# A change to a kernel

A Trainium2 kernel in raw Bass. Each change is traced through the code before it is run; then its result is given, and at the end why.

## The kernel

This version passes the check below. Parts that the changes do not touch are left out, as marked.

~~~python
from contextlib import ExitStack
import numpy as np
import concourse.bass as bass
from concourse import mybir
# ... lines 5 to 10 stand in the diff
P = 128
EPS = 1e-5
BIG = 2.0 ** 100
SLOPE = 0.2
TINY = 1e-16
class Step:
    def __init__(self, k, u, unroll, total):
        self.k, self.u, self.unroll, self.total = k, u, unroll, total
    def back(self, d):
        return Step(self.k, self.u - d, self.unroll, self.total)
    @property
    def n(self):
        return self.k * self.unroll + self.u
    def real(self):
        return not isinstance(self.k, int) or 0 <= self.n < self.total
    def first(self, count):
        return isinstance(self.k, int) and self.n < count
    def slot(self, ring):
# ... lines 29 to 45 stand in the diff
    E, RBF = edge_attr_64.shape
    NH0 = 8
    HD0 = H // NH0
    _, NH1, HD1 = a_l.shape
    HE = HD1 + 1
    NT = -(-N // P)
    NLAST = N - (NT - 1) * P
    COLS = 16
    NBLK = -(-E // (P * COLS))
    CC = NBLK * COLS
    REST = E - (NBLK - 1) * P * COLS
    RP, RR = REST // COLS, REST % COLS
    QUADS = CC // 4
    GJ = 2
    GE = GJ * P
    NG = (E + NT * (GE - 1)) // GE
    NG = -(-NG // 4) * 4
    NS = NG * GE
    MINUSED = -(-E // GE)
    REC = H + 4
    KVX = 3 * H
    ROW1 = NH1 * HE + NH1
# ... lines 68 to 70 left out
    kvx_dram = nc.dram_tensor("node_kvx", [N, KVX], F32, kind="Internal").ap()
    row1_dram = nc.dram_tensor("node_row1", [N, ROW1], F32, kind="Internal").ap()
    with ExitStack() as ctx:
        def sb(name, shape, dt=F32):
            return ctx.enter_context(nc.sbuf_tensor(name, shape, dt))
        def sem(name):
            return ctx.enter_context(nc.semaphore(name))
# ... lines 78 to 90 left out
        bqkv = sb("bqkv", [P, KVX])
# ... lines 92 to 97 left out
        gate_bc = sb("gate_bc", [P, 1])
# ... lines 99 to 107 left out
        acc0 = work[:, 0:NT * H].rearrange("p (t n) -> p t n", t=NT)
        acc1 = work[:, NT * H:NT * (H + NH1 * HE)].rearrange("p (t n) -> p t n", t=NT)
        hl = sb("hl", [P, NT, NH1])
        hrmax = sb("hrmax", [P, NT, NH1])
        mrun = sb("mrun", [P, NT, NH1])
# ... lines 113 to 116 left out
        tot_i = sb("tot_i", [P, NT], I32)
        nch = sb("nch", [P, NT])
        gend = sb("gend", [P, NT])
        off = sb("off", [P, NT])
# ... lines 121 to 127 stand in the diff
        at = [0]
        def carve(n):
            v = arena[:, at[0]:at[0] + n]
# ... lines 131 to 137 stand in the diff
        rbfT = carve(2 * 2 * P).rearrange("p (s c e) -> p s c e", s=2, c=2)
        hidT = carve(2 * 4 * 2 * P).rearrange("p (s m h e) -> p s m h e", s=2, m=2, h=2)
        recA = carve(4 * 4 * REC).rearrange("p (s c n) -> p s c n", s=4, c=4)
        src_i = carve(CC).bitcast(I32)
        dst_i = carve(CC).bitcast(I32)
# ... lines 143 to 148 left out
        recB = carve(8 * GJ * REC).rearrange("p (s c n) -> p s c n", s=8, c=GJ)
        kvx_g = carve(4 * GJ * KVX).rearrange("p (s c n) -> p s c n", s=4, c=GJ)
        prod = carve(GJ * H).rearrange("p (c n) -> p c n", c=GJ)
        msgP = carve(2 * GJ * H).rearrange("p (s c n) -> p s c n", s=2, c=GJ)
        msgA = carve(2 * GJ * H).rearrange("p (s c n) -> p s c n", s=2, c=GJ)
# ... lines 154 to 161 left out
        row1_g = carve(8 * GJ * ROW1).rearrange("p (s c n) -> p s c n", s=8, c=GJ)
        msg1 = carve(2 * GJ * NH1 * HE).rearrange("p (s c n) -> p s c n", s=2, c=GJ)
# ... lines 164 to 174 left out
        sc = sb("sc", [P, 2, GJ, NH0])
        smax = sb("smax", [P, GJ])
        pe_ = sb("pe_", [P, 2, GJ, NH0])
        psum_ = sb("psum_", [P, GJ])
        prec = sb("prec", [P, GJ])
        attn = sb("attn", [P, GJ, NH0])
# ... lines 181 to 187 stand in the diff
        es = sb("es", [P, GJ, NH1])
        em = sb("em", [P, 2, GJ, NH1])
        ew = sb("ew", [P, 2, GJ, NH1])
        ps = ctx.enter_context(nc.psum_tensor("ps", [P, 8, 512], F32))
        tr = (ps[:, 0, 0:2 * P], ps[:, 7, 0:2 * P])
        S = {}
        def s(name):
            if name not in S:
                S[name] = sem(name)
            return S[name]
# ... lines 198 to 203 stand in the diff
        def _(sp):
            def chunks(w):
                return w.rearrange("(c p) n -> p c n", p=P)
# ... lines 207 to 221 left out
            for i, v in enumerate((bk, bv, bq)):
                sp.dma_start(bqkv[:, i * H:(i + 1) * H], row_bc(v, H)).then_inc(s("w_in"), 16)
# ... lines 224 to 231 left out
            with nc.allow_non_contiguous_dma(reason="256 values, once"):
                sp.dma_start(b1_sb[:, :], b1.rearrange("(c p) -> p c", p=P)).then_inc(s("w_in"), 16)
            sp.dma_start(gate_bc[:, :], row_bc(gate, 1)).then_inc(s("w_in"), 16)
            def store_kvx(st):
                i = st.n
# ... lines 237 to 245 stand in the diff
            sp.wait_ge(s("zg_ready"), 1)
            def zero_group(st):
                g = sp.value_load(zg_i[0:1, bass.ds(st.n, 1)], min_val=0, max_val=NG + NT - 1)
# ... lines 249 to 256 stand in the diff
                    sp.wait_ge(s("rbf_used"), 4 * st.n - 4)
                sp.dma_start(rbf[:, st.slot(2), :, :],
                             edge_attr_64[bass.ds(st.n * (P * COLS), P * COLS), :].rearrange(
                                 "(p j) n -> p j n", j=COLS)).then_inc(s(f"rbf_in{st.slot(2)}"), 16)
            run(sp, NBLK - 1, 2, 0, load_rbf)
# ... lines 262 to 269 left out
            for r in range(4):
                sp.wait_ge(s(f"scattered{r}"), 16 * 4 * (QUADS // 4))
            def load_rec(st):
                if not st.first(8):
                    sp.wait_ge(s("rec_used"), st.n - 7)
# ... lines 275 to 278 left out
            def store_row1(st):
                i = st.n
                sp.wait_ge(s("hr_ready"), i + 1)
                rows = NLAST if isinstance(i, int) and i == NT - 1 else P
# ... lines 283 to 285 left out
            def store_out(st):
                i = st.n
                sp.wait_ge(s("out_ready"), i + 1)
                rows = NLAST if isinstance(i, int) and i == NT - 1 else P
                sp.dma_start(out[bass.ds(i * P, rows), :], outb[0:rows, st.slot(2), :]).then_inc(
# ... lines 291 to 295 left out
        def _(pool):
# ... lines 297 to 301 left out
                      allow_small_or_imprecise_dtypes=True).then_inc(s("iota"), 1)
            pool.iota(row_no[:, :], [[0, 1]], base=1, channel_multiplier=1,
                      allow_small_or_imprecise_dtypes=True).then_inc(s("iota"), 1)
# ... lines 305 to 310 stand in the diff
            def residual(st):
                i = st.n
                pool.wait_ge(s("h_ready"), i + 1)
                alone(pool)
                pool.tensor_tensor(xs[:, bass.ds(i, 1), :].rearrange("p a n -> p (a n)"),
                                   xs[:, bass.ds(i, 1), :].rearrange("p a n -> p (a n)"),
                                   hq[:, bass.ds(i, 1), :].rearrange("p a n -> p (a n)"), ALU.add).then_inc(
                                       s("xh"), 1)
                pool.wait_ge(s("xh"), i + 1)
                alone(pool)
                pool.tensor_tensor(xs[:, bass.ds(i, 1), :].rearrange("p a n -> p (a n)"),
                                   xs[:, bass.ds(i, 1), :].rearrange("p a n -> p (a n)"),
                                   bo_bc[:, :], ALU.add).then_inc(s("xhb"), 1)
# ... lines 324 to 345 stand in the diff
                        rec_dram[:, :], bass.IndirectOffsetOnAxis(ap=idxA[:, st.slot(4), c:c + 1], axis=0),
                        recA[:, st.slot(4), c, :], None, bounds_check=NS - 1, oob_is_err=False).then_inc(
                            s(f"scattered{st.slot(4)}"), 16)
            run(pool, QUADS, 4, 2, scatter)
            pool.memset(acc0[:, :, :], 0.0).then_inc(s("acc_zero"), 1)
# ... lines 351 to 358 stand in the diff
                pool.wait_ge(s("idxB_ready"), st.n + 1)
                if not st.first(4):
                    pool.wait_ge(s("rec_used"), st.n - 3)
                    pool.wait_ge(s("msgA_ready"), st.n - 3)
                alone(pool)
                for j in range(GJ):
                    pool.indirect_dma_start(
                        kvx_g[:, st.slot(4), j, :], None, kvx_dram[:, :],
                        bass.IndirectOffsetOnAxis(ap=idxB[:, st.slot(4), j:j + 1], axis=0)).then_inc(
                            s(f"kvx_in{st.slot(4)}"), 16)
            run(pool, NG, 8, 0, gather0)
            pool.wait_ge(s("acc0_done"), NG)
            for r in range(2):
# ... lines 372 to 374 left out
                pool.memset(v.rearrange("p (h d) -> p h d", d=HE)[:, :, HD1:HE], 1.0).then_inc(s("row1_one"), 1)
            def products(st):
# ... lines 377 to 380 left out
                heads = row1[:, r, 0:NH1 * HE].rearrange("p (h d) -> p h d", d=HE)[:, :, 0:HD1]
# ... lines 382 to 407 left out
        def _(act):
# ... lines 409 to 411 left out
            def relu_h(st):
                i = st.n
                act.activation(hq[:, bass.ds(i, 1), :].rearrange("p a n -> p (a n)"),
                               xs[:, bass.ds(i, 1), :].rearrange("p a n -> p (a n)"), ACT.Relu,
                               bias=nmr[:, bass.ds(i, 1)], scale=rstd[:, bass.ds(i, 1)]).then_inc(s("h_ready"), 1)
# ... lines 417 to 425 left out
            run(act, NT, 2, 0, lambda st: copy_xnT(st) if st.real() else None)
            act.wait_ge(s("pos_ready"), 1)
            def mlp(st):
                if st.real():
# ... lines 430 to 435 stand in the diff
                    if not st.first(2):
                        act.wait_ge(s("row_mm"), 2 * st.n - 2)
                    for m in range(2):
# ... lines 439 to 445 stand in the diff
                for j in range(GJ):
                    act.activation(away[:, r, j, :], iota1[:, :], ACT.Abs, bias=srcB[:, st.slot(4), j:j + 1],
                                   scale=-1.0).then_inc(away_ready, 1)
# ... lines 449 to 451 left out
                act.activation(oneh[:, r8, :, :], away[:, r, :, :], ACT.Relu, bias=1.0, scale=-1.0).then_inc(made, 1)
            act.wait_ge(s("acc_zero"), 4)
            def layer0(st):
                e = st.back(4)
                if e.real():
                    act.wait_ge(s("sc_ready"), e.n + 1)
                    if not e.first(2):
                        act.wait_ge(s("attn"), e.n - 1)
                    r = e.slot(2)
                    act.activation(pe_[:, r, :, :], sc[:, r, :, :], ACT.Exp, scale=float(HD0) ** -0.5).then_inc(
                        s("exp0"), 1)
                if st.real():
                    r, r8 = st.slot(4), st.slot(8)
# ... lines 465 to 490 left out
            def node1(st):
# ... lines 492 to 503 left out
                if st.real():
# ... lines 505 to 508 left out
                    act.copy(h2c[:, r, :], ps[:, 1 + r, 0:H]).then_inc(s("h2c"), 1)
            run(act, NT, 2, 1, node1)
            act.wait_ge(s("meta_s"), NG)
            def layer1(st):
                e = st.back(6)
                if e.real():
                    act.wait_ge(s("em"), e.n + 1)
# ... lines 516 to 518 left out
                    act.activation(ew[:, r, :, :], em[:, r, :, :], ACT.Exp).then_inc(s("exp1"), 1)
                e = st.back(4)
                if e.real():
# ... lines 522 to 528 stand in the diff
                    if not st.first(4):
                        old = st.back(4)
                        act.wait_ge(s(f"row1_in{old.slot(8)}"), 32 * old.turn(8) + 32)
                    m = meta_s[:, bass.ds(st.n, 1), :, :].rearrange("p a c n -> p (a c) n")
# ... lines 533 to 536 left out
                if c.real():
                    r = c.slot(2)
                    act.wait_ge(s("oneh_tr1"), c.n + 1)
                    if not c.first(2):
                        act.wait_ge(s("hr_mm"), c.n - 1)
                    act.activation(pen[:, r, :], tr[r], ACT.Copy, bias=-BIG, scale=BIG).then_inc(s("pen"), 1)
                    if not c.first(4):
                        act.wait_ge(s("hm_mm"), c.n - 3)
# ... lines 545 to 548 left out
        def _(dve):
# ... lines 550 to 558 left out
            def tile(t, i):
                return t[:, bass.ds(i, 1), :].rearrange("p a n -> p (a n)")
            def stats(name, source, ready):
# ... lines 562 to 567 left out
                for i in range(NT):
                    ins = dve.bn_aggr(mv[:, i, :], st6[:, i, :])
                link(ins)
            def rstds(n):
                dve.tensor_scalar(rstd[:, :], mv[:, :, 1], EPS, None, ALU.add).then_inc(s(f"var{n}"), 1)
                dve.wait_ge(s(f"std{n}"), 1)
                link(dve.reciprocal(rstd[:, :], rstd[:, :]))
                dve.scalar_tensor_tensor(nmr[:, :], mv[:, :, 0], -1.0, rstd[:, :], ALU.mult, ALU.mult).then_inc(
# ... lines 576 to 582 left out
            rstds(2)
            dve.wait_ge(s("w_in"), 16 * 19)
# ... lines 585 to 604 stand in the diff
            link(dve.tensor_copy(tile_f[:, :], part_i[:, :]))
            link(dve.tensor_single_scalar(part_i[:, :], src_i[:, :], P - 1, ALU.bitwise_and))
            dve.tensor_scalar(meta_in[:, :, 1], part_i[:, :], 1.0, None, ALU.add).then_inc(s("meta_in"), 1)
            dve.tensor_copy(meta_in[:, :, 2], dst_i[:, :]).then_inc(s("meta_in"), 1)
            dve.tensor_copy(meta_in[:, :, 0], cut_in[:, :]).then_inc(s("meta_in"), 1)
            for b in range(NT):
                ins = dve.tensor_scalar(oh[:, b, :], tile_f[:, :], float(b), None, ALU.is_equal)
# ... lines 612 to 627 left out
            link(dve.tensor_tensor(zg_f[:, 0:NT], zg_f[:, 0:NT], spare, ALU.subtract))
            link(dve.tensor_tensor(zg_f[:, 0:NT], zg_f[:, 0:NT], keep, ALU.mult))
            dve.tensor_tensor(zg_i[:, :], zg_f[:, 0:NT], spare, ALU.add).then_inc(s("zg_ready"), 1)
            cmp = rank[:, :, 0:NG]
            for b in range(NT):
# ... lines 633 to 639 stand in the diff
                                             ALU.add, ALU.max)
            link(ins)
            link(dve.tensor_tensor(rank[:, :, :], rank[:, :, :], oh[:, :, :], ALU.mult))
            link(dve.reduce_sum(pos_f[:, :], rank.rearrange("p b c -> p c b"), axis=AX.X))
            link(dve.tensor_scalar(tile_f[:, :], tile_f[:, :], float(NT) - 0.5, SKIP, ALU.is_gt, ALU.mult))
            dve.scalar_tensor_tensor(pos_i[:, :], pos_f[:, :], -1.0, tile_f[:, :], ALU.add, ALU.add).then_inc(
                s("pos_ready"), 1)
            def mlp(st):
# ... lines 648 to 655 left out
                if st.real():
                    r = st.slot(4)
                    if not st.first(4):
                        dve.wait_ge(s(f"scattered{r}"), 64 * st.turn(4))
                    dve.tensor_copy(recA[:, r, :, H:REC], meta_in[:, bass.ds(st.n * 4, 4), :]).then_inc(
                        s("metaA_ready"), 1)
                    for t in range(2):
                        dve.wait_ge(s("row_mm"), 2 * st.n + t + 1)
                        dve.tensor_tensor(recA[:, r, 2 * t:2 * t + 2, 0:H],
                                          ps[:, 5 + t, :].rearrange("p (c n) -> p c n", c=2),
                                          b2_bc[:, :].unsqueeze(1).to_broadcast([P, 2, H]),
                                          ALU.add).then_inc(s("recA_ready"), 1)
            dve.wait_ge(s("meta_in"), 3)
            run(dve, QUADS, 4, 2, mlp)
# ... lines 670 to 731 stand in the diff
                dve.tensor_tensor(tile(xs, i), tile(xs, i), ps[:, 1 + st.slot(2), 0:H], ALU.add).then_inc(s("x1"), 1)
            run(dve, NT, 2, 0, lambda st: node1(st) if st.real() else None)
            stats("x1", xs, s("x1"))
            rstds(3)
            def node2(st):
# ... lines 737 to 747 left out
                dve.reduce_sum(tile(hl, i), hal[:, r, :].rearrange("p (h d) -> p h d", d=HD1), axis=AX.X).then_inc(
                    s("hl_ready"), 1)
                dve.reduce_sum(row1[:, r, NH1 * HE:ROW1], har[:, r, :].rearrange("p (h d) -> p h d", d=HD1),
# ... lines 751 to 828 stand in the diff
            link(dve.reciprocal(den[:, :, :], den[:, :, :]))
            def finish(st):
                i, r = st.n, st.slot(2)
                if not st.first(2):
                    dve.wait_ge(s(f"out_stored{r}"), 16 * st.turn(2))
                ob = outb[:, r, :]
                dve.tensor_tensor(ob.rearrange("p (h d) -> p h d", d=HD1),
                                  tile(acc1, i).rearrange("p (h d) -> p h d", d=HE)[:, :, 0:HD1],
                                  tile(den, i).unsqueeze(2).to_broadcast([P, NH1, HD1]), ALU.mult).then_inc(
                                      s("out_div"), 1)
                dve.wait_ge(s("out_div"), i + 1)
                dve.tensor_tensor(ob, ob, tile(xs, i), ALU.add).then_inc(s("out_ready"), 1)
            run(dve, NT, 2, 0, lambda st: finish(st) if st.real() else None)
        @block.tensor
        def _(pe):
# ... lines 844 to 848 left out
            def node0(st):
                if st.real():
                    i, r = st.n, st.slot(2)
# ... lines 852 to 858 stand in the diff
                    i, r = st.n, st.slot(2)
                    pe.wait_ge(s("xnT"), i + 1)
                    if not st.first(2):
                        pe.wait_ge(s("q_ready"), i - 1)
                    for c in range(2):
                        pe.matmul(ps[:, 1 + r, :], xnT[:, r, c, :], wqkv[:, c, 0:2 * H], start=c == 0, stop=c == 1)
                    for c in range(2):
# ... lines 866 to 872 stand in the diff
            pe.matmul(ps[:, 5, NT:2 * NT], upper[:, :], cnt[:, :], start=True, stop=True).then_inc(s("cnt_mm"), 1)
            pe.wait_ge(s("q_ready"), NT)
            pe.wait_ge(s("pos_ready"), 1)
            def mlp8(k2, u):
                st = Step(k2, u, 8, QUADS)
# ... lines 878 to 889 left out
            def mlp_rest(st):
                st1 = st.back(1)
                if st1.real():
# ... lines 893 to 896 left out
                    for m in range(2):
                        for half in range(2):
                            rows = slice(half * RBF, (half + 1) * RBF)
                            ins = pe.matmul(ps[:, 1 + 2 * r + half, m * 256:m * 256 + 256],
# ... lines 901 to 905 left out
                if st2.real():
                    n, r = st2.n, st2.slot(2)
                    pe.wait_ge(s("hidT"), 2 * n + 2)
                    for t in range(2):
                        if not st2.first(1):
                            pe.wait_ge(s("recA_ready"), 2 * n + t - 1)
                        for half in range(2):
                            for m in range(2):
                                ins = pe.matmul(ps[:, 5 + t, half * H:(half + 1) * H],
# ... lines 915 to 921 left out
            def one_hot_T(st, made, copied, done):
                n, r, r8 = st.n, st.slot(2), st.slot(8)
# ... lines 924 to 927 left out
            def layer0(st):
# ... lines 929 to 932 left out
                if c.real():
                    n, r, r8 = c.n, c.slot(2), c.slot(8)
                    pe.wait_ge(s("rec_used"), n + 1)
                    if not c.first(2):
                        pe.wait_ge(s("acc0_done"), n - 1)
                    for j in range(GJ):
                        pe.matmul(ps[:, 3 + r, 0:H], oneh[:, r8, j, :], msgP[:, r, j, :], start=j == 0, stop=False)
                    pe.wait_ge(s("msgA_ready"), n + 1)
                    for j in range(GJ):
                        ins = pe.matmul(ps[:, 3 + r, 0:H], oneh[:, r8, j, :], msgA[:, r, j, :], start=False,
                                        stop=j == GJ - 1)
                    ins.then_inc(s("agg0_ready"), 1)
# ... lines 945 to 951 stand in the diff
                    for j in range(GJ):
# ... lines 953 to 959 stand in the diff
                    if st.real():
                        i, r = st.n, st.slot(2)
                        if tr_ready is not None:
                            pe.wait_ge(tr_ready, i + 1)
                        if not st.first(2):
                            pe.wait_ge(copied, i - 1)
                        v = src_of(st)
                        transposes(r, v[0], v[1], tr_done)
                    st = st.back(1)
                    if st.real():
                        i, r = st.n, st.slot(2)
                        pe.wait_ge(copied, i + 1)
                        if not st.first(2):
                            pe.wait_ge(bank_free, i - 1)
                        for c in range(2):
                            ins = pe.matmul(ps[:, 1 + r, 0:H], aT[:, r, c, :], w[:, c, :], start=c == 0, stop=c == 1)
                        ins.then_inc(mm_done, 1)
# ... lines 977 to 982 left out
            body = proj(transpose_acc, None, s("aT"), s("a_tr"), wo_sb, s("wo_mm"), s("x1"))
# ... lines 984 to 988 left out
            def layer1(st):
# ... lines 990 to 993 left out
                if c.real():
                    n, r, r4 = c.n, c.slot(2), c.slot(4)
# ... lines 996 to 999 left out
                    for j in range(GJ):
                        ins = pe.matmul(ps[:, 3 + r, j * 8:j * 8 + 8], onehT4[:, r4, j, :],
# ... lines 1002 to 1004 left out
                if d.real():
                    n, r, r8 = d.n, d.slot(2), d.slot(8)
# ... lines 1007 to 1009 left out
                    for j in range(GJ):
                        ins = pe.matmul(ps[:, 5 + r, 0:NH1 * HE], oneh[:, r8, j, :], msg1[:, r, j, :],
# ... lines 1012 to 1014 left out
                if b.real():
                    n, r, r8 = b.n, b.slot(2), b.slot(8)
# ... lines 1017 to 1020 left out
                    for j in range(GJ):
# ... lines 1022 to 1025 left out
                        ins = pe.matmul(bank.rearrange("p (h e) -> p h e", h=NH1), ident_b[:, :],
# ... lines 1027 to 1055 left out
~~~

## The check

Each version is built for the chip and then run in the instruction-level simulator with its race detector on. The run must end, and the outputs must be finite and agree with the reference within bounds. A version can fail by a data race, a semaphore race, a deadlock, NaN or inf, wrong values, a read of memory that it has not written, or a refusal by the build. The simulator fills memory that was never written with NaN and refuses most reads of bytes that still belong to an earlier tile.

## Change 1, to the kernel above

~~~diff
--- before.py
+++ after.py
@@ -5,6 +5,8 @@
 ALU = mybir.AluOpType
 ACT = mybir.ActivationFunctionType
 AX = mybir.AxisListType
+DVE = mybir.EngineType.DVE
+PE = mybir.EngineType.PE
 F32 = mybir.dt.float32
 BF16 = mybir.dt.bfloat16
 I32 = mybir.dt.int32
@@ -29,17 +31,21 @@
         return self.u % ring
     def turn(self, ring):
         return self.k * (self.unroll // ring) + self.u // ring
-def run(eng, total, unroll, lag, body):
-    head = -(-(lag + max(unroll, 4)) // unroll) * unroll
-    tail = total // unroll * unroll
-    for t in range(min(head, tail)):
-        body(Step(t // unroll, t % unroll, unroll, total))
+def run(eng, total, unroll, lag, body, block=None):
+    head = min(-(-(lag + max(unroll, 4)) // unroll), total // unroll)
+    tail = total // unroll
+    def turn(k, steps):
+        if block is not None:
+            block(k)
+        for u in range(steps):
+            body(Step(k, u, unroll, total))
+    for k in range(head):
+        turn(k, unroll)
     if tail > head:
-        with eng.Fori(head // unroll, tail // unroll) as k:
-            for u in range(unroll):
-                body(Step(k, u, unroll, total))
-    for t in range(max(tail, min(head, tail)), total + lag):
-        body(Step(t // unroll, t % unroll, unroll, total))
+        with eng.Fori(head, tail) as k:
+            turn(k, unroll)
+    for k in range(tail, -(-(total + lag) // unroll)):
+        turn(k, min(unroll, total + lag - k * unroll))
 def gnn_kernel(nc, x, src, dst, edge_attr_64, edge_weight, w1, b1, w2, b2, ln_w, ln_b, wq, bq, wk, bk,
                wv, bv, wo, bo, gate, W, a_l, a_r, out):
     N, H = x.shape
@@ -121,7 +127,7 @@
         zg_f = sb("zg_f", [P, 3 * NT])
         zg_i = sb("zg_i", [P, NT], I32)
         gt_f = sb("gt_f", [P, NG])
-        gt_i = sb("gt_i", [P, NG], I32)
+        gt_i = sb("gt_i", [P, 8 + NG + 8], I32)
         meta_s = sb("meta_s", [P, NG, GJ, 2])
         arena_n = 13056
         arena = sb("arena", [P, arena_n])
@@ -131,7 +137,7 @@
             at[0] += n
             assert at[0] <= arena_n, at[0]
             return v
-        kvx_st = carve(2 * KVX).rearrange("p (s n) -> p s n", s=2)
+        kvx_st = carve(4 * KVX).rearrange("p (s n) -> p s n", s=4)
         xnT = carve(2 * H).rearrange("p (s c e) -> p s c e", s=2, c=2)
         at[0] = 0
         rbf = carve(2 * COLS * RBF).rearrange("p (s c n) -> p s c n", s=2, c=COLS)
@@ -181,7 +187,7 @@
         gmax = sb("gmax", [P, NH1])
         zz = sb("zz", [P, NH1])
         hm = sb("hm", [P, 4, 2 * NH1])
-        mdiff = sb("mdiff", [P, 2, NH1])
+        mdiff = sb("mdiff", [P, 8, NH1])
         mscale = sb("mscale", [P, 8, NH1])
         ez = sb("ez", [P, GJ, NH1])
         el = sb("el", [P, GJ, NH1])
@@ -198,6 +204,11 @@
         block = ctx.enter_context(nc.Block())
         def alone(eng):
             eng.sem_inc(s("waited_" + ("pool" if eng is nc.gpsimd else "dve")), 1)
+        def tiles_of(eng, k, lag):
+            _, values = nc.values_load_multi_w_load_instructions(
+                gt_i[0:1, bass.ds(k * 8 + (8 - lag), 8)], engines=(eng,), min_val=0, max_val=NT - 1,
+                skip_runtime_bounds_check_because="the table's values are bounded by the minimum with NT - 1")
+            return values
         def row_bc(v, n):
             return v.partition_broadcast(P)
         @block.sync
@@ -237,9 +248,9 @@
                 sp.wait_ge(s("xn_ready"), i + 1)
                 sp.wait_ge(s("kv_ready"), i + 1)
                 rows = NLAST if isinstance(i, int) and i == NT - 1 else P
-                sp.dma_start(kvx_dram[bass.ds(i * P, rows), :], kvx_st[0:rows, st.slot(2), :]).then_inc(
-                    s(f"kvx_out{st.slot(2)}"), 16)
-            run(sp, NT, 2, 0, lambda st: store_kvx(st) if st.real() else None)
+                sp.dma_start(kvx_dram[bass.ds(i * P, rows), :], kvx_st[0:rows, st.slot(4), :]).then_inc(
+                    s(f"kvx_out{st.slot(4)}"), 16)
+            run(sp, NT, 4, 0, lambda st: store_kvx(st) if st.real() else None)
             sp.wait_ge(s("const"), 3)
             sp.dma_start(rec_dram[MINUSED * GE:NS, :].rearrange("(g p j) n -> p g (j n)", p=P, j=GJ),
                          zrows[:, :].unsqueeze(1).to_broadcast([P, NG - MINUSED, GJ * REC])).then_inc(s("zeroed"), 16)
@@ -249,8 +260,8 @@
                 sp.dma_start(rec_dram[bass.ds(g * GE, GE), :].rearrange("(p j) n -> p (j n)", j=GJ),
                              zrows[:, :]).then_inc(s("zeroed"), 16)
             run(sp, NT, 1, 0, zero_group)
-            sp.wait_ge(s("kvx_out0"), 16 * (NT - NT // 2))
-            sp.wait_ge(s("kvx_out1"), 16 * (NT // 2))
+            for r in range(4):
+                sp.wait_ge(s(f"kvx_out{r}"), 16 * ((NT - r + 3) // 4))
             sp.wait_ge(s("q_ready"), NT)
             def load_rbf(st):
                 if not st.first(2):
@@ -305,6 +316,7 @@
             pool.iota(iota_g[:, :], [[1, NG]], base=0, channel_multiplier=0,
                       allow_small_or_imprecise_dtypes=True).then_inc(s("iota"), 1)
             pool.memset(ones[:, :], 1.0).then_inc(s("const"), 1)
+            pool.memset(gt_i[:, :], 0).then_inc(s("gt_fill"), 1)
             pool.memset(zrows[:, :], 0.0).then_inc(s("const"), 1)
             pool.memset(meta_in[:, :, :], 0.0).then_inc(s("const"), 1)
             pool.wait_ge(s("w_in"), 16 * 19)
@@ -324,22 +336,21 @@
             run(pool, NT, 1, 0, residual)
             def affine(st):
                 i = st.n
-                xn = kvx_st[:, st.slot(2), 2 * H:3 * H]
+                xn = kvx_st[:, st.slot(4), 2 * H:3 * H]
                 pool.wait_ge(s("xn_norm"), i + 1)
                 alone(pool)
                 pool.tensor_tensor(xn, xn, lnw_bc[:, :], ALU.mult).then_inc(s("xn_w"), 1)
                 pool.wait_ge(s("xn_w"), i + 1)
                 alone(pool)
                 pool.tensor_tensor(xn, xn, lnb_bc[:, :], ALU.add).then_inc(s("xn_ready"), 1)
-            run(pool, NT, 2, 0, lambda st: affine(st) if st.real() else None)
+            run(pool, NT, 4, 0, lambda st: affine(st) if st.real() else None)
             pool.wait_ge(s("zeroed"), 16 * (NT + 1))
             def scatter(st):
                 st = st.back(2)
                 if not st.real():
                     return
                 pool.wait_ge(s("idxA_ready"), st.n + 1)
-                pool.wait_ge(s("metaA_ready"), st.n + 1)
-                pool.wait_ge(s("recA_ready"), 2 * st.n + 2)
+                pool.wait_ge(s("rows_cut"), st.n + 1)
                 alone(pool)
                 for c in range(4):
                     pool.indirect_dma_start(
@@ -351,8 +362,8 @@
             pool.memset(acc1[:, :, :], 0.0).then_inc(s("acc_zero"), 1)
             pool.memset(hrmax[:, :, :], -BIG).then_inc(s("acc_zero"), 1)
             pool.memset(mrun[:, :, :], -BIG).then_inc(s("acc_zero"), 1)
-            pool.wait_ge(s("kvx_out0"), 16 * (NT - NT // 2))
-            pool.wait_ge(s("kvx_out1"), 16 * (NT // 2))
+            for r in range(4):
+                pool.wait_ge(s(f"kvx_out{r}"), 16 * ((NT - r + 3) // 4))
             for r in range(4):
                 pool.wait_ge(s(f"scattered{r}"), 16 * 4 * (QUADS // 4))
             def gather0(st):
@@ -430,6 +441,15 @@
                     if not st.first(4):
                         act.wait_ge(s(f"scattered{st.slot(4)}"), 64 * st.turn(4))
                     act.copy(idxA[:, st.slot(4), :], pos_i[:, bass.ds(st.n * 4, 4)]).then_inc(s("idxA_ready"), 1)
+                c = st.back(2)
+                if c.real():
+                    act.wait_ge(s("metaA_ready"), c.n + 1)
+                    for t in range(2):
+                        act.wait_ge(s("recA_ready"), 2 * c.n + t + 1)
+                        for i in (2 * t, 2 * t + 1):
+                            row = recA[:, c.slot(4), i, :]
+                            ins = act.activation(row[:, 0:H], row[:, 0:H], ACT.Copy, scale=row[:, H:H + 1])
+                    ins.then_inc(s("rows_cut"), 1)
                 st = st.back(1)
                 if st.real():
                     act.wait_ge(s("hid_mm"), st.n + 1)
@@ -439,7 +459,7 @@
                         bank = 1 + 2 * st.slot(2)
                         act.activation(hidT[:, st.slot(2), m, :, :], ps[:, bank:bank + 2, m * 256:m * 256 + 256],
                                        ACT.Silu, bias=b1_sb[:, m:m + 1]).then_inc(s("hidT"), 1)
-            run(act, QUADS, 4, 1, mlp)
+            run(act, QUADS, 4, 2, mlp)
             def one_hot(st, src_ready, away_ready, made, used):
                 n, r, r8 = st.n, st.slot(2), st.slot(8)
                 act.wait_ge(src_ready, n + 1)
@@ -522,7 +542,7 @@
                     act.wait_ge(s("mdiff"), e.n + 1)
                     if not e.first(8):
                         act.wait_ge(s("acc1_scaled"), e.n - 7)
-                    act.activation(mscale[:, e.slot(8), :], mdiff[:, e.slot(2), :], ACT.Exp).then_inc(
+                    act.activation(mscale[:, e.slot(8), :], mdiff[:, e.slot(8), :], ACT.Exp).then_inc(
                         s("mscale"), 1)
                 if st.real():
                     r = st.slot(4)
@@ -585,20 +605,20 @@
             dve.wait_ge(s("xh"), NT)
             def node0(st):
                 if st.real():
-                    i, r = st.n, st.slot(2)
-                    if not st.first(2):
-                        dve.wait_ge(s(f"kvx_out{r}"), 16 * st.turn(2))
+                    i, r = st.n, st.slot(4)
+                    if not st.first(4):
+                        dve.wait_ge(s(f"kvx_out{r}"), 16 * st.turn(4))
                     dve.tensor_scalar(kvx_st[:, r, 2 * H:3 * H], tile(hq, i), rstd[:, bass.ds(i, 1)],
                                       nmr[:, bass.ds(i, 1)], ALU.mult, ALU.add).then_inc(s("xn_norm"), 1)
-                st = st.back(1)
+                st = st.back(3)
                 if st.real():
                     i, r = st.n, st.slot(2)
                     dve.wait_ge(s("qkv_mm"), i + 1)
-                    dve.tensor_tensor(kvx_st[:, r, 0:2 * H], ps[:, 1 + r, :], bqkv[:, 0:2 * H], ALU.add).then_inc(
-                        s("kv_ready"), 1)
+                    dve.tensor_tensor(kvx_st[:, st.slot(4), 0:2 * H], ps[:, 1 + r, :], bqkv[:, 0:2 * H],
+                                      ALU.add).then_inc(s("kv_ready"), 1)
                     dve.tensor_tensor(tile(hq, i), ps[:, 3 + r, 0:H], bqkv[:, 2 * H:3 * H], ALU.add).then_inc(
                         s("q_ready"), 1)
-            run(dve, NT, 2, 1, node0)
+            run(dve, NT, 4, 3, node0)
             dve.wait_ge(s("edges_in"), 16 * 9)
             dve.wait_ge(s("const"), 3)
             link(dve.tensor_single_scalar(part_i[:, :], src_i[:, :], 7, ALU.arith_shift_right))
@@ -633,7 +653,8 @@
                 ins = dve.tensor_scalar(cmp[:, b, :], iota_g[:, :], gend[:, b:b + 1], None, ALU.is_ge)
             link(ins)
             link(dve.reduce_sum(gt_f[:, :], cmp.rearrange("p b g -> p g b"), axis=AX.X))
-            dve.tensor_scalar(gt_i[:, :], gt_f[:, :], float(NT - 1), None, ALU.min).then_inc(s("gt_ready"), 1)
+            dve.wait_ge(s("gt_fill"), 1)
+            dve.tensor_scalar(gt_i[:, 8:8 + NG], gt_f[:, :], float(NT - 1), None, ALU.min).then_inc(s("gt_ready"), 1)
             dve.wait_ge(s("gt_ready"), 1)
             for b in range(NT):
                 ins = dve.tensor_tensor_scan(rank[:, b, :], oh[:, b, :], oh[:, b, :], off[:, b:b + 1],
@@ -670,62 +691,63 @@
             dve.wait_ge(s("acc_zero"), 4)
             def heads(v):
                 return v.rearrange("p c (h d) -> p c h d", d=HD0)
+            tiles = {}
+            def tiles0(k):
+                tiles[7] = tiles_of(DVE, k, 7)
             def layer0(st):
-                a = st.back(3)
-                if a.real():
-                    r, r4, r8, n = a.slot(2), a.slot(4), a.slot(8), a.n
-                    dve.wait_ge(s("qe_ready"), n + 1)
-                    dve.wait_ge(s(f"kvx_in{r4}"), 32 * a.turn(4) + 32)
-                    dve.tensor_tensor(prod[:, :, :], ps[:, 1 + r, :].rearrange("p (c n) -> p c n", c=GJ),
-                                      kvx_g[:, r4, :, 0:H], ALU.mult).then_inc(s("qk"), 1)
-                    dve.wait_ge(s("qk"), n + 1)
-                    if not a.first(2):
-                        dve.wait_ge(s("exp0"), n - 1)
-                    dve.reduce_sum(sc[:, r, :, :], heads(prod), axis=AX.X).then_inc(s("qk_sum"), 1)
-                    dve.wait_ge(s(f"rec_in{r8}"), 16 * a.turn(8) + 16)
-                    dve.wait_ge(s("qk_sum"), n + 1)
-                    dve.tensor_tensor(sc[:, r, :, :], sc[:, r, :, :],
-                                      recB[:, r8, :, H:H + 1].to_broadcast([P, GJ, NH0]), ALU.mult).then_inc(
-                                          s("qk_cut"), 1)
-                    dve.wait_ge(s("qk_cut"), n + 1)
-                    dve.reduce_max(smax[:, :], sc[:, r, :, :], axis=AX.X).then_inc(s("qk_max"), 1)
-                    dve.wait_ge(s("qk_max"), n + 1)
-                    dve.tensor_tensor(sc[:, r, :, :], sc[:, r, :, :],
+                a, b, c = st.back(3), st.back(5), st.back(7)
+                if a.real():
+                    ra, na = a.slot(2), a.n
+                    dve.wait_ge(s("qe_ready"), na + 1)
+                    dve.wait_ge(s(f"kvx_in{a.slot(4)}"), 32 * a.turn(4) + 32)
+                    dve.tensor_tensor(prod[:, :, :], ps[:, 1 + ra, :].rearrange("p (c n) -> p c n", c=GJ),
+                                      kvx_g[:, a.slot(4), :, 0:H], ALU.mult).then_inc(s("qk"), 1)
+                if b.real():
+                    rb, nb = b.slot(2), b.n
+                    xn_b, v_b = kvx_g[:, b.slot(4), :, 2 * H:3 * H], kvx_g[:, b.slot(4), :, H:2 * H]
+                    if not b.first(2):
+                        dve.wait_ge(s("agg0_ready"), nb - 1)
+                    dve.tensor_tensor(msgP[:, rb, :, :], recB[:, b.slot(8), :, 0:H], xn_b, ALU.mult).then_inc(
+                        s("rec_used"), 1)
+                    dve.wait_ge(s("exp0"), nb + 1)
+                    dve.reduce_sum(psum_[:, :], pe_[:, rb, :, :], axis=AX.X).then_inc(s("psum"), 1)
+                if a.real():
+                    dve.wait_ge(s("qk"), na + 1)
+                    dve.reduce_sum(sc[:, ra, :, :], heads(prod), axis=AX.X).then_inc(s("qk_sum"), 1)
+                if b.real():
+                    dve.wait_ge(s("psum"), nb + 1)
+                    dve.reciprocal(prec[:, :], psum_[:, :]).then_inc(s("prec"), 1)
+                if c.real():
+                    acc = tile(acc0, tiles[7][st.u])
+                    if not b.real():
+                        dve.wait_ge(s("acc0_done"), c.n)
+                    dve.wait_ge(s("agg0_ready"), c.n + 1)
+                    dve.tensor_tensor(acc, acc, ps[:, 3 + c.slot(2), 0:H], ALU.add).then_inc(s("acc0_done"), 1)
+                if a.real():
+                    dve.wait_ge(s(f"rec_in{a.slot(8)}"), 16 * a.turn(8) + 16)
+                    dve.wait_ge(s("qk_sum"), na + 1)
+                    dve.tensor_tensor(sc[:, ra, :, :], sc[:, ra, :, :],
+                                      recB[:, a.slot(8), :, H:H + 1].to_broadcast([P, GJ, NH0]),
+                                      ALU.mult).then_inc(s("qk_cut"), 1)
+                if b.real():
+                    dve.wait_ge(s("prec"), nb + 1)
+                    dve.scalar_tensor_tensor(attn[:, :, :], pe_[:, rb, :, :], gate_bc[:, 0:1],
+                                             prec[:, :].unsqueeze(2).to_broadcast([P, GJ, NH0]),
+                                             ALU.mult, ALU.mult).then_inc(s("attn"), 1)
+                if a.real():
+                    dve.wait_ge(s("qk_cut"), na + 1)
+                    dve.reduce_max(smax[:, :], sc[:, ra, :, :], axis=AX.X).then_inc(s("qk_max"), 1)
+                if b.real():
+                    dve.wait_ge(s("attn"), nb + 1)
+                    dve.tensor_tensor(heads(msgA[:, rb, :, :]), heads(v_b),
+                                      attn[:, :, :].unsqueeze(3).to_broadcast([P, GJ, NH0, HD0]),
+                                      ALU.mult).then_inc(s("msgA_ready"), 1)
+                if a.real():
+                    dve.wait_ge(s("qk_max"), na + 1)
+                    dve.tensor_tensor(sc[:, ra, :, :], sc[:, ra, :, :],
                                       smax[:, :].unsqueeze(2).to_broadcast([P, GJ, NH0]), ALU.subtract).then_inc(
                                           s("sc_ready"), 1)
-                b = st.back(5)
-                if b.real():
-                    r, r4, r8, n = b.slot(2), b.slot(4), b.slot(8), b.n
-                    if not b.first(2):
-                        dve.wait_ge(s("agg0_ready"), n - 1)
-                    for j in range(GJ):
-                        ins = dve.scalar_tensor_tensor(msgP[:, r, j, :], recB[:, r8, j, 0:H],
-                                                       recB[:, r8, j, H:H + 1], kvx_g[:, r4, j, 2 * H:3 * H],
-                                                       ALU.mult, ALU.mult)
-                    ins.then_inc(s("rec_used"), 1)
-                    dve.wait_ge(s("exp0"), n + 1)
-                    dve.reduce_sum(psum_[:, :], pe_[:, r, :, :], axis=AX.X).then_inc(s("psum"), 1)
-                    dve.wait_ge(s("psum"), n + 1)
-                    dve.reciprocal(prec[:, :], psum_[:, :]).then_inc(s("prec"), 1)
-                    dve.wait_ge(s("prec"), n + 1)
-                    if not b.first(1):
-                        dve.wait_ge(s("msgA_ready"), n)
-                    dve.scalar_tensor_tensor(attn[:, :, :], pe_[:, r, :, :], gate_bc[:, 0:1],
-                                             prec[:, :].unsqueeze(2).to_broadcast([P, GJ, NH0]),
-                                             ALU.mult, ALU.mult).then_inc(s("attn"), 1)
-                    dve.wait_ge(s("attn"), n + 1)
-                    dve.tensor_tensor(heads(msgA[:, r, :, :]), heads(kvx_g[:, r4, :, H:2 * H]),
-                                      attn[:, :, :].unsqueeze(3).to_broadcast([P, GJ, NH0, HD0]),
-                                      ALU.mult).then_inc(s("msgA_ready"), 1)
-                c = st.back(7)
-                if c.real():
-                    t = dve.value_load(gt_i[0:1, bass.ds(c.n, 1)], min_val=0, max_val=NT - 1)
-                    dve.wait_ge(s("agg0_ready"), c.n + 1)
-                    if not c.first(1):
-                        dve.wait_ge(s("acc0_done"), c.n)
-                    dve.tensor_tensor(tile(acc0, t), tile(acc0, t), ps[:, 3 + c.slot(2), 0:H], ALU.add).then_inc(
-                        s("acc0_done"), 1)
-            run(dve, NG, 8, 7, layer0)
+            run(dve, NG, 8, 7, layer0, tiles0)
             def node1(st):
                 i = st.n
                 dve.wait_ge(s("wo_mm"), i + 1)
@@ -751,78 +773,71 @@
                                axis=AX.X).then_inc(s("hr_ready"), 1)
             run(dve, NT, 2, 0, lambda st: node2(st) if st.real() else None)
             dve.wait_ge(s("hl_ready"), NT)
+            def tiles1(k):
+                tiles[3] = tiles_of(DVE, k, 3)
+                tiles[8] = tiles_of(DVE, k, 8)
             def layer1(st):
-                a = st.back(3)
-                if a.real():
-                    n, r, r4 = a.n, a.slot(2), a.slot(4)
-                    t = dve.value_load(gt_i[0:1, bass.ds(n, 1)], min_val=0, max_val=NT - 1)
-                    dve.wait_ge(s("hr_mm"), n + 1)
-                    if not a.first(1):
-                        dve.wait_ge(s("hrmax"), n)
+                a, b, c, d = st.back(3), st.back(5), st.back(6), st.back(8)
+                if a.real():
+                    na, ta = a.n, tiles[3][st.u]
+                    m_a = hm[:, a.slot(4), NH1:2 * NH1]
+                    dve.wait_ge(s("hr_mm"), na + 1)
                     dve.tensor_reduce(gmax[:, :], ps[:, 1:3, :].rearrange(
                         "p j (h e) -> p h j e", h=NH1), AX.XY, ALU.max).then_inc(s("gmax"), 1)
-                    if not a.first(4):
-                        dve.wait_ge(s("hm_mm"), n - 3)
-                    dve.tensor_copy(hm[:, r4, 0:NH1], tile(hl, t)).then_inc(s("hm_hl"), 1)
-                    dve.wait_ge(s("gmax"), n + 1)
-                    dve.tensor_tensor(tile(hrmax, t), tile(hrmax, t), gmax[:, :], ALU.max).then_inc(s("hrmax"), 1)
-                    dve.wait_ge(s("hrmax"), n + 1)
-                    dve.tensor_tensor(zz[:, :], tile(hrmax, t), tile(hl, t), ALU.add).then_inc(s("zz"), 1)
-                    dve.wait_ge(s("zz"), n + 1)
-                    dve.scalar_tensor_tensor(hm[:, r4, NH1:2 * NH1], zz[:, :], SLOPE, zz[:, :],
-                                             ALU.mult, ALU.max).then_inc(s("hm_ready"), 1)
-                    dve.wait_ge(s("hm_ready"), n + 1)
-                    if not a.first(2):
-                        dve.wait_ge(s("mscale"), n - 1)
-                    if not a.first(1):
-                        dve.wait_ge(s("mrun"), n)
-                    dve.tensor_tensor(mdiff[:, r, :], tile(mrun, t), hm[:, r4, NH1:2 * NH1],
-                                      ALU.subtract).then_inc(s("mdiff"), 1)
-                    dve.wait_ge(s("mdiff"), n + 1)
-                    alone(dve)
-                    dve.tensor_copy(tile(mrun, t), hm[:, r4, NH1:2 * NH1]).then_inc(s("mrun"), 1)
-                d = st.back(8)
+                    dve.tensor_copy(hm[:, a.slot(4), 0:NH1], tile(hl, ta)).then_inc(s("hm_hl"), 1)
+                if b.real():
+                    nb, rb = b.n, b.slot(2)
+                    hme = ps[:, 3 + rb, 0:2 * GJ * NH1].rearrange("p (c n) -> p c n", c=GJ)
+                    dve.wait_ge(s("hm_mm"), nb + 1)
+                    dve.tensor_tensor(ez[:, :, :], hme[:, :, 0:NH1], row1_g[:, b.slot(8), :, NH1 * HE:ROW1],
+                                      ALU.add).then_inc(s("ez"), 1)
+                if a.real():
+                    dve.wait_ge(s("gmax"), na + 1)
+                    dve.tensor_tensor(tile(hrmax, ta), tile(hrmax, ta), gmax[:, :], ALU.max).then_inc(s("hrmax"), 1)
+                if b.real():
+                    dve.wait_ge(s("ez"), nb + 1)
+                    dve.scalar_tensor_tensor(el[:, :, :], ez[:, :, :], SLOPE, ez[:, :, :], ALU.mult,
+                                             ALU.max).then_inc(s("el"), 1)
+                if a.real():
+                    dve.wait_ge(s("hrmax"), na + 1)
+                    dve.tensor_tensor(zz[:, :], tile(hrmax, ta), tile(hl, ta), ALU.add).then_inc(s("zz"), 1)
+                if b.real():
+                    dve.wait_ge(s("el"), nb + 1)
+                    dve.tensor_tensor(es[:, :, :], el[:, :, :], hme[:, :, NH1:2 * NH1], ALU.subtract).then_inc(
+                        s("es"), 1)
+                if a.real():
+                    dve.wait_ge(s("zz"), na + 1)
+                    dve.scalar_tensor_tensor(m_a, zz[:, :], SLOPE, zz[:, :], ALU.mult, ALU.max).then_inc(
+                        s("hm_ready"), 1)
+                if b.real():
+                    dve.wait_ge(s("es"), nb + 1)
+                    dve.tensor_scalar(em[:, rb, :, :], es[:, :, :], 0.0, None, ALU.min).then_inc(s("em"), 1)
                 if d.real():
-                    n, r = d.n, d.slot(2)
-                    t = dve.value_load(gt_i[0:1, bass.ds(n, 1)], min_val=0, max_val=NT - 1)
-                    dve.wait_ge(s("mscale"), n + 1)
-                    if not d.first(1):
-                        dve.wait_ge(s("acc1_done"), n)
-                    at1 = tile(acc1, t)
-                    dve.tensor_tensor(at1.rearrange("p (h d) -> p h d", d=HE), at1.rearrange("p (h d) -> p h d", d=HE),
+                    acc = tile(acc1, tiles[8][st.u])
+                    if not b.real():
+                        dve.wait_ge(s("acc1_done"), d.n)
+                    dve.wait_ge(s("mscale"), d.n + 1)
+                    dve.tensor_tensor(acc.rearrange("p (h d) -> p h d", d=HE), acc.rearrange("p (h d) -> p h d", d=HE),
                                       mscale[:, d.slot(8), :].unsqueeze(2).to_broadcast([P, NH1, HE]),
                                       ALU.mult).then_inc(s("acc1_scaled"), 1)
-                    dve.wait_ge(s("acc1_scaled"), n + 1)
-                    dve.wait_ge(s("agg1_ready"), n + 1)
-                    dve.tensor_tensor(at1, at1, ps[:, 5 + r, 0:NH1 * HE], ALU.add).then_inc(s("acc1_done"), 1)
-                c = st.back(6)
+                if a.real():
+                    dve.wait_ge(s("hm_ready"), na + 1)
+                    dve.tensor_tensor(mdiff[:, a.slot(8), :], tile(mrun, ta), m_a, ALU.subtract).then_inc(
+                        s("mdiff"), 1)
+                    dve.tensor_copy(tile(mrun, ta), m_a).then_inc(s("mrun"), 1)
+                if d.real():
+                    dve.wait_ge(s("agg1_ready"), d.n + 1)
                 if c.real():
-                    n, r, r8 = c.n, c.slot(2), c.slot(8)
-                    dve.wait_ge(s("exp1"), n + 1)
-                    if not c.first(2):
-                        dve.wait_ge(s("agg1_ready"), n - 1)
-                    dve.tensor_tensor(msg1[:, r, :, :].rearrange("p c (h d) -> p c h d", d=HE),
-                                      row1_g[:, r8, :, 0:NH1 * HE].rearrange("p c (h d) -> p c h d", d=HE),
-                                      ew[:, r, :, :].unsqueeze(3).to_broadcast([P, GJ, NH1, HE]),
+                    dve.wait_ge(s("exp1"), c.n + 1)
+                    dve.tensor_tensor(msg1[:, c.slot(2), :, :].rearrange("p c (h d) -> p c h d", d=HE),
+                                      row1_g[:, c.slot(8), :, 0:NH1 * HE].rearrange("p c (h d) -> p c h d", d=HE),
+                                      ew[:, c.slot(2), :, :].unsqueeze(3).to_broadcast([P, GJ, NH1, HE]),
                                       ALU.mult).then_inc(s("msg1_ready"), 1)
-                b = st.back(5)
-                if b.real():
-                    n, r, r8 = b.n, b.slot(2), b.slot(8)
-                    dve.wait_ge(s("hm_mm"), n + 1)
-                    hme = ps[:, 3 + r, 0:2 * GJ * NH1].rearrange("p (c n) -> p c n", c=GJ)
-                    dve.tensor_tensor(ez[:, :, :], hme[:, :, 0:NH1], row1_g[:, r8, :, NH1 * HE:ROW1],
-                                      ALU.add).then_inc(s("ez"), 1)
-                    dve.wait_ge(s("ez"), n + 1)
-                    dve.scalar_tensor_tensor(el[:, :, :], ez[:, :, :], SLOPE, ez[:, :, :], ALU.mult,
-                                             ALU.max).then_inc(s("el"), 1)
-                    dve.wait_ge(s("el"), n + 1)
-                    dve.tensor_tensor(es[:, :, :], el[:, :, :], hme[:, :, NH1:2 * NH1], ALU.subtract).then_inc(
-                        s("es"), 1)
-                    dve.wait_ge(s("es"), n + 1)
-                    if not b.first(2):
-                        dve.wait_ge(s("exp1"), n - 1)
-                    dve.tensor_scalar(em[:, r, :, :], es[:, :, :], 0.0, None, ALU.min).then_inc(s("em"), 1)
-            run(dve, NG, 8, 8, layer1)
+                if d.real():
+                    dve.wait_ge(s("acc1_scaled"), d.n + 1)
+                    dve.tensor_tensor(acc, acc, ps[:, 5 + d.slot(2), 0:NH1 * HE], ALU.add).then_inc(
+                        s("acc1_done"), 1)
+            run(dve, NG, 8, 8, layer1, tiles1)
             dve.wait_ge(s("acc1_done"), NG)
             accv = acc1.rearrange("p t (h d) -> p t h d", d=HE)
             link(dve.tensor_scalar(den[:, :, :], accv[:, :, :, HD1], TINY, None, ALU.add))
@@ -852,7 +867,7 @@
                     pe.wait_ge(s("xn_ready"), i + 1)
                     if not st.first(2):
                         pe.wait_ge(s("xnT"), i - 1)
-                    xn = kvx_st[:, r, 2 * H:3 * H]
+                    xn = kvx_st[:, st.slot(4), 2 * H:3 * H]
                     transposes(r, xn[:, 0:P], xn[:, P:2 * P], s("xn_tr"))
                 st = st.back(1)
                 if st.real():
@@ -866,7 +881,7 @@
                         ins = pe.matmul(ps[:, 3 + r, 0:H], xnT[:, r, c, :], wqkv[:, c, 2 * H:3 * H],
                                         start=c == 0, stop=c == 1)
                     ins.then_inc(s("qkv_mm"), 1)
-            run(pe, NT, 2, 1, node0)
+            run(pe, NT, 4, 1, node0)
             pe.wait_ge(s("cnt_ready"), 1)
             pe.wait_ge(s("const"), 3)
             pe.matmul(ps[:, 5, 0:NT], ones[:, :], cnt[:, :], start=True, stop=True)
@@ -945,7 +960,7 @@
                 b = st.back(2)
                 if b.real():
                     n, r = b.n, b.slot(2)
-                    t = pe.value_load(gt_i[0:1, bass.ds(n, 1)], min_val=0, max_val=NT - 1)
+                    t = q_tiles[0][st.u]
                     pe.wait_ge(s("onehT0"), n + 1)
                     if not b.first(2):
                         pe.wait_ge(s("qk"), n - 1)
@@ -953,7 +968,10 @@
                         ins = pe.matmul(ps[:, 1 + r, j * H:(j + 1) * H], onehT[:, r, j, :],
                                         hq[:, bass.ds(t, 1), :].rearrange("p a n -> p (a n)"), start=True, stop=True)
                     ins.then_inc(s("qe_ready"), 1)
-            run(pe, NG, 8, 7, layer0)
+            q_tiles = {}
+            def tiles0(k):
+                q_tiles[0] = tiles_of(PE, k, 2)
+            run(pe, NG, 8, 7, layer0, tiles0)
             pe.wait_ge(s("acc0_done"), NG)
             def proj(src_of, tr_ready, copied, tr_done, w, mm_done, bank_free):
                 def body(st):
~~~

### Trace

**Step 1. Hunks in order.**
- `run` counts in turns and takes an optional `block(k)`. `DVE` and `PE` names are added.
- `gt_i` grows to `[P, 8+NG+8]`. `kvx_st` grows to 4 slots, `mdiff` to 8.
- `tiles_of` loads 8 tile numbers per turn.
- `store_kvx`, `affine` and both `node0` use `slot(4)`; semaphores `kvx_out0..3`.
- Pool: memset of `gt_i` (`gt_fill`); `scatter` waits on `rows_cut`.
- ACT `mlp`: in-place multiply of `recA` rows by the cut, lag 2. `mscale` reads `mdiff` `slot(8)`.
- DVE `layer0` and `layer1`: stages interleaved, many waits removed. PE takes `t` from `q_tiles`.

**Step 2. `run`.** Unroll 8, lag 8: head = ceil(16/8) = 2 turns, so symbolic steps start at n = 16 and `back(8)` gives 8 or more. Every `first` limit is passed by then. Unroll 4, lag 3: head 2, first symbolic n is 8, `back(3)` gives 5 ≥ 4. Unroll 4, lag 0: head 1, n = 4, enough for `first(4)`. The tail turn has `min(unroll, total + lag - k*unroll)` steps, with integer `k`. Does the last tile fall into the loop with P rows in `store_kvx`? NT is odd in this kernel, so it is no multiple of 4 and the last tile stays in the integer tail. Closed.

**Step 3. Table bounds.** `k*8 + (8-lag)` plus st.u is 8+n for n = k*8+u-lag, which is right. At k = 0, lag 8 starts at 0 and lag 3 at 5, inside the zeroed pad. For the last turn with NG%8 = 0: k*8 = NG, and lag 2 ends at NG+14, lag 3 at NG+13, both within NG+16. With NG%8 = 4, k*8 = NG+4: lag 3 ends at NG+17 and lag 2 at NG+18, past the end. NG is rounded only to 4, and N and E are not printed. Ordinary shapes such as N=1000, E=16000 give 70, rounded to 72; N=1024, E=16384 gives 71, rounded to 72. This stays an open risk that the printed lines do not decide.

**Step 4. `gt_i` writers.** Pool fills it; DVE has `wait_ge(s("gt_fill"), 1)` before writing 8:8+NG, then waits `gt_ready`. PE reads after `pos_ready`, which DVE raises later, so both writes are ordered before it. Values are at most NT-1.

**Step 5. `kvx_st` space.** Now floats 0:3072, with xnT at 3072:3584. The later views are rbf 0:2048, rbfT 2048:2560, hidT 2560:4608, recA 4608:8768, src_i beyond. The new overlap reaches rbfT and hidT. SP waits on all four `kvx_out` and on `q_ready` NT before it loads rbf, and rbfT and hidT come from that load. Count per slot: (NT-r+3)//4 equals the tiles with i%4 = r. Closed by those waits.

**Step 6. `node0`.** DVE step i writes xn(i), then kv(i-3). Slot reuse waits for store i-4, which needs `kv_ready` i-3, produced in DVE step i-1. No cycle. PE's reads of xn come before `qkv_mm`, hence before `kv_ready` and the store. q(i-3) overwrites hq, read by xn_norm three steps earlier; PE's path to `qkv_mm` depends on that instruction.

**Step 7. Cut multiply.** ACT waits `metaA_ready` c.n+1 and `recA_ready` 2c.n+t+1; t = 0 covers rows 0,1 and t = 1 rows 2,3. Column H holds the cut from `meta_in[:, :, 0]`. The scale is a legal [P,1] operand. Scatter waits `rows_cut`, behind both older waits transitively. Cycle? ACT step t needs recA(t-2), from DVE step t, needing `row_mm` from hidT(t-2), which ACT wrote in step t-1. No visible cycle; PE's printed part asks only `recA_ready` 2n+t-1. In `layer0`, msgP drops its cut factor, while scores still multiply by column H, so values agree.

**Step 8. `layer0` on DVE, step s.** na = s-3, nb = s-5, c = s-7.
- sc[ra] was guarded by `exp0` na-1 = s-4. Now `exp0` nb+1 = s-4 stands ahead of the reduce. Equal.
- acc0 RAW without `acc0_done`: the wait on `psum` or `qk` of this step covers an instruction issued after the previous add. The Trainium skill's PSUM page gives VectorE a strict FIFO, so its finish implies the earlier one's; the code's `link(ins)` after loops uses the same inference. In the tail with no b, the explicit wait remains.
- attn, prec, smax, prod: their previous readers precede an instruction awaited in this step or were awaited themselves.
- recB and kvx_g for b were awaited at stage a two steps earlier.
- agg0(c) needs `msgA_ready` from step s-2. No cycle.

**Step 9. `layer1`.** na = s-3, nb = s-5, c = s-6, d = s-8.
- hm slot 4: needs `hm_mm` ≥ na-3 = s-6; step s-1 waited for s-5. Closed.
- em: needs `exp1` ≥ nb-1 = s-6; step s-1 waited for exactly s-6.
- msg1: needs `agg1_ready` ≥ c-1 = s-7; d's wait is d.n+1 = s-7 and stands before c. At c = 2, d = 0 is real.
- mdiff with 8 slots: needs `mscale` ≥ na-7 = s-10; d waited s-7.
- acc1: `ez` or `el` waits follow the previous add; the tail has `acc1_done`.
- hrmax: awaited every step.
- ACT step s needs em(s-6) from DVE step s-1, so exp1 can proceed.

**Step 10. mrun.** `tensor_tensor(mdiff..., tile(mrun, ta), m_a, subtract)` is followed at once by `tensor_copy(tile(mrun, ta), m_a)`, and the old `wait_ge(s("mdiff"), n+1)` is gone. Is this write after read ordered? The Trainium skill's VectorE page warns of stale same-engine reads after writes; here the reader is first in a FIFO engine and has likely consumed its input before the copy's results land. On the machine it is safe. Whether the detector counts it is not printed. The next step's read of mrun comes after a wait on `gmax`, issued later than the copy. m_a itself was awaited through `hm_ready`.

**Step 11. Registers.** DVE holds 16 loaded tile values per turn in `layer1`, PE 8. The Trainium skill does not say a register limit; this is a small build risk.

**Step 12. Weighing.** No certain fault follows from the printed lines. The riskiest new access is the mrun copy right behind its reader, closed by VectorE's FIFO order; next is the table end if NG%8 = 4, then register pressure. The forecast is that the version passes, with a data race report on mrun or an out-of-range slice as the main alternatives.

Verdict before the run: it passes the check (chance of passing: 69 in 100).

### Result

The version failed with a data race.

~~~text
RaceCondition: Single-core race (core 0)
WRITE(mrun) without proper synchronization with prior op READ(mrun) which is DVE instruction #3437, but this WRITE is only synchronized with DVE instructions through #3436.
Prior Instruction I-4598 : DVE TensorTensor out=[dt.float32@mdiff_set:[[32, 128], [1, 4]]] in=[dt.float32@mrun_set:R[DVE_tmp_4599][[100, 128], [1, 4]], dt.float32@hm_set+4:[[32, 128], [1, 4]]] op=AluOpType.subtract  update:S[mdiff]++1
Current Instruction I-4601 : DVE TensorCopy out=[dt.float32@mrun_set:R[DVE_tmp_4599][[100, 128], [1, 4]]] in=[dt.float32@hm_set+4:[[32, 128], [1, 4]]]  update:S[mrun]++1
~~~

## Trying a fix

Step 10 found this pair but called it closed. I-4598, DVE #3437, reads mrun for `mdiff`; I-4601, the `tensor_copy`, overwrites it, ordered only through #3436, the `hm_ready` producer. FIFO issue does not count. The deleted `mdiff` wait must return, with its `alone(dve)`; other reused buffers have later waits.

~~~diff
--- before.py
+++ after.py
@@ -825,4 +825,6 @@
                     dve.tensor_tensor(mdiff[:, a.slot(8), :], tile(mrun, ta), m_a, ALU.subtract).then_inc(
                         s("mdiff"), 1)
+                    dve.wait_ge(s("mdiff"), na + 1)
+                    alone(dve)
                     dve.tensor_copy(tile(mrun, ta), m_a).then_inc(s("mrun"), 1)
                 if d.real():
~~~

The wait for `mdiff` at na + 1 covers the subtract that reads mrun, so the copy is ordered behind it. The awaited increment comes from the instruction just issued, so no cycle arises. The next step's `gmax` wait still orders the copy before the following read. The b, c and d stages of `layer1` may not have run before the stop; their recounted waits hold, but a hidden race there is the main remaining risk. Chance of passing: 85 in 100.

The patched version passed the check.

The run confirms that the race is gone and that the later stages of `layer1`, which the forecast held open, raise no other fault; it was not run on a chip. The patch cures it and takes back only this one removed wait. `alone(dve)` was not tested alone. "must return" is too strong: a copy behind the next step's `gmax` wait would be ordered too, still ahead of the next read; that form was not run.

## Why change 1 failed

The rule comes from the message: a DVE write over bytes that an earlier DVE instruction reads needs a wait or an explicit drain that covers the reader. In the passing kernel `dve.wait_ge(s("mdiff"), n + 1)` did that. Harm on a chip is not settled by these runs: the stale same-engine reads measured on the Trainium skill's VectorE page are reads after writes, while this pair is a write after a read.

The trace in hindsight. Step 10 found the exact pair and the missing `wait_ge(s("mdiff"), n+1)`, then closed it with "On the machine it is safe", although it left open whether the detector counts queue order. The verdict rested on that.

The printed code pointed to the answer. The passing kernel waited on `mdiff` before this copy, and the new code keeps waits such as `gmax`, `hrmax` and `zz` between dependent DVE instructions. Step 8's own inference, that an awaited instruction covers those issued before it, needs some wait after the reader; here there is none before the copy. The claim in steps 10 and 12 that FIFO order closes the access is false for the check.

Step 3's arithmetic holds: lag 3 would end at NG+17 and lag 2 at NG+18 if NG%8 = 4. The patched version has the same table and loads, so no failure came of it in this run. Step 11's register concern did not come true there either.

To carry over. When a reordering of DVE work removes a semaphore wait, look for every write over bytes that an earlier DVE instruction reads, and name the remaining wait that covers that reader; queue order alone does not satisfy the race detector.
